# A change to a kernel

A Trainium2 kernel in raw Bass. Each change is traced through the code before it is run; then its result is given, and at the end why.

## The inputs

The reference program's inputs, by name, type and shape:

~~~text
L0_attn_a_x: float32 [16, 256, 128]
L0_attn_a_Wq: float32 [128, 128]
L0_attn_a_bq: float32 [128]
L0_attn_a_Wk: float32 [128, 128]
L0_attn_a_bk: float32 [128]
L0_attn_a_Wv: float32 [128, 128]
L0_attn_a_bv: float32 [128]
L0_attn_a_Wp: float32 [128, 128]
L0_attn_a_bp: float32 [128]
L0_attn_b_Wq: float32 [128, 128]
L0_attn_b_bq: float32 [128]
L0_attn_b_Wk: float32 [128, 128]
L0_attn_b_bk: float32 [128]
L0_attn_b_Wv: float32 [128, 128]
L0_attn_b_bv: float32 [128]
L0_attn_b_Wo: float32 [128, 128]
L0_attn_b_bo: float32 [128]
L0_attn_b_rel_emb: float32 [257, 8]
L0_ffn_gate_weight: float32 [8, 128]
L0_ffn_w1: float32 [8, 512, 128]
L0_ffn_b1: float32 [8, 512]
L0_ffn_w2: float32 [8, 128, 512]
L0_ffn_b2: float32 [8, 128]
~~~

## The kernel

This version passes the check below. Parts that the changes do not touch are left out, as marked.

~~~python
from contextlib import ExitStack
import concourse.bass as bass
from concourse import mybir
F32 = mybir.dt.float32
F16 = mybir.dt.float16
I32 = mybir.dt.int32
ALU = mybir.AluOpType
ACT = mybir.ActivationFunctionType
AX = mybir.AxisListType
P = 128
B, T, D = 16, 256, 128
NT = B * T
TILES = NT // P
HEADS, DH = 16, 8
G = 4
SLOTS = HEADS // G
KH = T // P
NB = 2
PAIRS = B // NB
GT = NB * T
QH = T // 2
QCOLS = NB * HEADS * QH
EXPERTS, HID = 8, 512
HC = HID // P
BLOCKS = NT // 512
GATED = 4 * 128 * 6
EPS = 1e-5
REL = 2 * T - 1
REL_MAX = 128
MROW = 24
MSCALE = 256.0
SCALE = float(DH) ** -0.5
ONE = 2
BLK = 10
# ... lines 35 to 45 left out
        self.ready = sem("ready")
# ... lines 47 to 68 left out
        self.qm = sem("qm")
# ... lines 70 to 93 left out
    def __init__(self, sem):
        self.cnt = sem("cnt")
        self.tot = sem("tot")
        self.step = sem("step")
        self.gate = sem("gate")
# ... lines 99 to 107 left out
        self.mm1 = sem("mm1")
        self.high = sem("high")
        self.gelu = sem("gelu")
        self.gated = sem("gated")
        self.b2_used = sem("b2_used")
        self.mm2 = sem("mm2")
        self.low = sem("low")
        self.begun = [self.gelu, self.gated, self.b2_used, self.mm2, self.low]
def network(nc, x, wa, wb, bias_a, bias_b, bv_a, bv_b, bp_a, bp_b, rel, masks, ident, gate, w1, b1, w2, b2, out):
    with ExitStack() as ctx:
        def sb(name, shape, dt):
            return ctx.enter_context(nc.sbuf_tensor(name, shape, dt))
# ... lines 120 to 143 left out
        share = sb("share", [P, 16384], F16)
        w1h, w1l, w2h, w2l = (share[:, 4096 * n:4096 * n + 4096] for n in range(4))
        qm = [share[:, 8192 * n:8192 * n + 8192] for n in range(2)]
# ... lines 147 to 185 left out
        ps = ctx.enter_context(nc.psum_tensor("ps", [P, 8, 512], F32))
        def region(u):
            return ps[:, 2 + u % 3, :]
        def sem(phase):
            return lambda name: ctx.enter_context(nc.semaphore(f"{phase}_{name}"))
        su = Setup(sem("setup"))
        LN = [LayerNorm(sem(f"ln{n}")) for n in range(4)]
        AT = [Attention(sem(f"attn{n}")) for n in "ab"]
        TH = [Threshold(sem(f"thr{n}")) for n in range(2)]
        FF = [Experts(sem(f"ffn{n}")) for n in range(2)]
        out_done = ctx.enter_context(nc.semaphore("out_done"))
        block = ctx.enter_context(nc.Block())
        def heads(cols, b, slot):
            return cols.rearrange("p (g b s q) -> p g b s q", g=G, b=NB, s=SLOTS)[:, :, b, slot, :]
        def since(eng, sem, n):
            if not isinstance(n, int) or n > 0:
                eng.wait_ge(sem, n)
        @block.sync
        def _(sp):
            for n in range(4):
                sp.dma_start(xs[:, 1024 * n:1024 * n + 1024], x[:, 1024 * n:1024 * n + 1024]).then_inc(su.x, 16)
            for dst, src in ((ident32, ident), (mask, masks), (qkb[0], bias_a), (qkb[1], bias_b), (bv[0], bv_a),
                             (bv[1], bv_b), (bp[0], bp_a), (bp[1], bp_b), (gt32, gate), (b1s, b1), (b2s, b2)):
                sp.dma_start(dst[:], src).then_inc(su.consts, 16)
            for dst, src in ((rawa, wa), (rawb, wb), (rawr, rel)):
                sp.dma_start(dst, src).then_inc(su.weights, 16)
            for s in FF:
                for sem in s.begun:
                    sp.sem_inc(sem, ONE)
            for a in range(2):
                s = AT[a]
                if a == 0:
                    for dst, src in ((raw1, w1), (raw2, w2)):
                        sp.dma_start(dst, src).then_inc(FF[0].raw, 16)
                with sp.Fori(0, PAIRS // 2) as i:
                    for k in range(4):
                        sp.wait_ge(s.m3h, 4 * i + k + 1)
                        dst = qm[k // 2][MROW:MROW + 1, k % 2 * QCOLS:(k % 2 + 1) * QCOLS]
                        sp.dma_start(dst.rearrange("p (k q) -> p k q", q=32), m3h[:]).then_inc(s.m_row, 16)
                if a == 1:
                    sp.wait_ge(s.s2, 32 * PAIRS)
                    for dst, src in ((raw1, w1), (raw2, w2)):
                        sp.dma_start(dst, src).then_inc(FF[1].raw, 16)
            sp.wait_ge(FF[1].gated, ONE + BLOCKS * EXPERTS)
            for n in range(4):
                sp.dma_start(out[:, 1024 * n:1024 * n + 1024], xs[:, 1024 * n:1024 * n + 1024]).then_inc(out_done, 16)
            sp.wait_ge(out_done, 64)
        QUERIES = range(4)
        KEYS_VALUES = range(4, 10)
        def beside(p, qh, projections, rel_on):
            t, pn = 2 * p + qh + 1, p + 1 + qh
            return [("relative", k, t) for k in range(16)] * rel_on + [("first", k, t) for k in range(16)] \
                + [("project", k, pn) for k in projections[:2]] + [("maxima", 0, t)] \
                + [("project", k, pn) for k in projections[2:]]
        def before(rel_on):
            return [("project", k, 0) for k in range(10)] + beside(0, -1, [], rel_on) + [("project", k, 1) for k in QUERIES]
        def portion(v, part, items, projections):
            early, late = len(projections[:2]), len(projections[2:])
            n = len(items) - early - late - 1
            if v < 6:
                c = 2 * v + part
                return range(n * c // 12, n * (c + 1) // 12 + (early + 1 if c == 11 else 0))
            n += early + 1
            return range(n + late * (v - 6) // 2, n + late * (v - 5) // 2) if part else []
        def bank(n):
            return ps[:, (0, 1, 5)[n % 3], :]
        def opening(work, count, first, rest):
            first(0)
            first(1)
            for n in (0, 1):
                rest(n)
                first(n + 2)
            for n in range(10):
                work(n)
            for n in range(2, 8):
                rest(n)
                if n < 6:
                    first(n + 2)
            for n in range(10, count):
                work(n)
        def closing(v, first, rest, lag):
            if v >= lag and v - lag < 7:
                first(v - lag)
            if v >= lag + 2:
                rest(v - lag - 2)
        def pe_setup(pe):
            pe.wait_ge(su.consts, 176)
            pe.wait_ge(su.weights, 48)
            for k in range(2 * BLK):
                raw = rawa if k < BLK else rawb
                if k == 0:
                    pe.wait_ge(su.binar, 1)
                if k >= 2:
                    pe.wait_ge(su.evac, k - 1)
                kk = k % BLK
                nc.tensor.transpose(ps[:, k % 2, 0:P], raw[:, kk * P:kk * P + P], ident32[:]).then_inc(su.tr, 1)
        def pe_ln(pe, s, after):
            banks = (0, 1) if after else (6, 7)
            def transposes(n):
                j = n % 2
                pe.wait_ge(s.normed, n + 1)
                pe.wait_ge(s.normed2, n + 1)
                since(pe, s.low, n - 1)
                for t in range(4):
                    m = nc.tensor.transpose(ps[:, banks[j], t * P:t * P + P], xn[after][:, j, t * P:t * P + P],
                                            ident32[:])
                m.then_inc(s.tr, 1)
            def logits(n):
                if not after:
                    return
                pe.wait_ge(s.low, n + 1)
                for t in range(4):
                    k = n * 4 + t
                    o = ps[:, 5, k * EXPERTS:(k + 1) * EXPERTS]
                    nc.tensor.matmul(o, xh[:, k * P:k * P + P], gth[:], start=True, stop=False)
                    nc.tensor.matmul(o, xh[:, k * P:k * P + P], gtl[:], start=False, stop=False)
                    m = nc.tensor.matmul(o, xl[:, k * P:k * P + P], gth[:], start=False, stop=True)
                m.then_inc(s.logit, 1)
            return transposes, logits
        def pe_attn(pe, a):
# ... lines 306 to 318 left out
            def prep(o, k, p):
                if k < 8:
# ... lines 321 to 323 left out
                    nc.tensor.matmul(o, wth[a][:, w], xl[:, tok], start=False, stop=False)
                    nc.tensor.matmul(o, wtl[a][:, w], xh[:, tok], start=False, stop=True).then_inc(s.proj, 1)
                else:
                    for j in range(2):
# ... lines 328 to 364 left out
            def max_transpose(o, t):
                pe.wait_ge(s.r2, t + 1)
                nc.tensor.transpose(o[:, 0:P], r2[:], ident32[:]).then_inc(s.rt, 1)
            def work(items, n, p, par, qh):
                if n >= 3:
                    left(*items[n - 3])
                kind, k, x = items[n]
                if kind == "project":
                    prep(bank(n), k, x)
                elif kind == "relative":
                    relative(bank(n), k, p, par, qh)
                elif kind == "first":
                    first_pass(bank(n), k, p, par, qh)
                else:
                    max_transpose(bank(n), x)
            def second_pass(v, t, par, qh):
# ... lines 381 to 385 left out
                for kh in range(KH):
# ... lines 387 to 389 left out
                    elif u >= 3:
                        pe.wait_ge(s.exp, 16 * t + u - 2)
                    scores(region(u), b, slot, kh, par, qh, True).then_inc(s.s2, 1)
            def pv(v, t, p, par):
                b, slot = v // 4, v % 4
# ... lines 395 to 412 left out
            def back_transpose(n):
                pe.wait_ge(s.a, n + 1)
                nc.tensor.transpose(ps[:, 7, 0:P], asb[:], ident32[:]).then_inc(s.at, 1)
            def project(n):
                pe.wait_ge(s.at_copy, n + 1)
                nc.tensor.matmul(ps[:, 7, 0:P], ats[:], wpt[a][:], start=True, stop=True).then_inc(s.pp, 1)
            def step(p, par, qh, projections, first=False, last=False):
                t = 2 * p + qh
                pn, parn, qn = (p, par, 1) if qh == 0 else (p + 1, 1 - par, 0)
                items = beside(p, qh, projections, rel_on)
                for v in range(8):
                    second_pass(v, t, par, qh)
                    if v == 0 and not last:
                        if qh == 0:
                            pe.wait_ge(s.evac, 8 * PAIRS if isinstance(p, int) and p == PAIRS - 1 else 8 * p + 12)
                        else:
                            pe.wait_ge(s.v_out, 4 * (p + 2))
                    for part in range(2):
                        if part == 0 and not first:
                            if v == 0:
                                pv(7, t - 1, p if qh else p - 1, par if qh else 1 - par)
                            if v == 1:
                                out_transpose(2 * t - 1)
                            if v == 2:
                                back_transpose(2 * t - 1)
                            if v == 3:
                                project(2 * t - 1)
                        if part == 0 and v == 5:
                            out_transpose(2 * t)
                        if part == 1 and v:
                            pv(v - 1, t, p, par)
                        if part == 1 and v == 6:
                            back_transpose(2 * t)
                        if part == 1 and v == 7:
                            project(2 * t)
                        for n in portion(v, part, items, projections) if not last else []:
                            work(items, n, pn, parn, qn)
                    if last:
                        closing(v, *next_ln, 1)
            items = before(rel_on)
            def begin(n):
                if n == 0:
                    pe.wait_ge(LN[2 * a].low, 1)
                if items[n] == ("project", 0, 1):
                    pe.wait_ge(LN[2 * a].low, 8)
                work(items, n, 0, 0, 0)
            next_ln = pe_ln(pe, LN[2 * a + 1], 1)
            opening(begin, len(items), *pe_ln(pe, LN[2 * a], 0))
            step(0, 0, 0, KEYS_VALUES, first=True)
            with pe.Fori(0, PAIRS // 2 - 1) as i:
                for par in range(2):
                    step(2 * i + par, par, 1, QUERIES)
                    step(2 * i + par + 1, 1 - par, 0, KEYS_VALUES)
            step(PAIRS - 2, 0, 1, [])
# ... lines 467 to 478 left out
        def pe_threshold(pe, s):
            pe.wait_ge(s.cnt, 1)
            nc.tensor.matmul(ps[:, 6, 0:1], ones16[:], cnt[:, 0:1], start=True, stop=True).then_inc(s.tot, 1)
            with pe.Fori(0, 15) as i:
                pe.wait_ge(s.cnt, 3 * i + 4)
                nc.tensor.matmul(ps[:, 6, 0:3], ones16[:], cnt[:], start=True, stop=True).then_inc(s.tot, 1)
            pe.wait_ge(s.cnt, 47)
            nc.tensor.matmul(ps[:, 6, 0:1], ones16[:], cnt[:, 0:1], start=True, stop=True).then_inc(s.tot, 1)
        def pe_ffn(pe, s, ln):
            def up(i, e):
                for c in range(HC):
                    n = HC * (EXPERTS * i + e) + c
                    since(pe, s.gelu, ONE + n - HC + 1)
                    w = slice(e * HID + c * P, e * HID + c * P + P)
                    tok = bass.ds(i * 512, 512)
                    nc.tensor.matmul(ps[:, c, :], w1h[:, w], xh[:, tok], start=True, stop=False)
                    nc.tensor.matmul(ps[:, c, :], w1h[:, w], xl[:, tok], start=False, stop=False)
                    nc.tensor.matmul(ps[:, c, :], w1l[:, w], xh[:, tok], start=False, stop=True).then_inc(s.mm1, 1)
            def down(i, e):
                n = EXPERTS * i + e
                hi, lo = ((hh, hl), (hh2, hl2))[e % 2]
                pe.wait_ge(s.low, ONE + HC * (n + 1))
                pe.wait_ge(s.high, HC * (n + 1))
                pe.wait_ge(s.gated, ONE + n - 1)
                for t in range(4):
                    for c in range(HC):
                        h = slice(c * 512 + t * P, c * 512 + t * P + P)
                        w = slice((e * HC + c) * P, (e * HC + c + 1) * P)
                        o = ps[:, 4 + e % 2, t * P:t * P + P]
                        nc.tensor.matmul(o, hi[:, h], w2h[:, w], start=c == 0, stop=False)
                        nc.tensor.matmul(o, hi[:, h], w2l[:, w], start=False, stop=False)
                        m = nc.tensor.matmul(o, lo[:, h], w2h[:, w], start=False, stop=c == HC - 1)
                m.then_inc(s.mm2, 1)
            def tokens(i, last):
                for e in range(1, EXPERTS + 1 - last):
                    up(i + e // EXPERTS, e % EXPERTS)
                    if e == 2:
                        pe.wait_ge(s.gst, i + 1)
                        pe.wait_ge(s.b2_used, ONE + i)
                        for t in range(4):
                            m = nc.tensor.transpose(ps[0:EXPERTS, 6, t * P:t * P + P],
                                                    gst[:, t * EXPERTS:(t + 1) * EXPERTS], ident32[:])
                        m.then_inc(s.gT, 1)
                    if e == 3:
                        pe.wait_ge(s.gTs, i + 1)
                        for t in range(4):
                            m = nc.tensor.matmul(ps[:, 7, t * P:t * P + P], gtt[:, t * P:t * P + P], b2s[:],
                                                 start=True, stop=True)
                        m.then_inc(s.b2, 1)
                    down(i, e - 1)
            pe.wait_ge(ln.low, 8)
            pe.wait_ge(ln.logit_out, 1)
            pe.wait_ge(s.w_high, 2)
            pe.wait_ge(s.w_low, 2)
            up(0, 0)
            with pe.Fori(0, BLOCKS - 1) as i:
                tokens(i, False)
            tokens(BLOCKS - 1, True)
            down(BLOCKS - 1, EXPERTS - 1)
        @block.tensor
        def _(pe):
            pe_setup(pe)
            pe.wait_ge(su.evac, 2 * BLK)
            pe.wait_ge(su.split, 1)
            pe_attn(pe, 0)
            pe_threshold(pe, TH[0])
            pe_ffn(pe, FF[0], LN[1])
            pe_attn(pe, 1)
            pe_threshold(pe, TH[1])
            pe_ffn(pe, FF[1], LN[3])
        def act_columns(act, s, k, tiles):
            act.wait_ge(s.col, k + 1)
            nc.scalar.activation(lnv[:, 3, tiles], lnv[:, 2, tiles], ACT.Sqrt).then_inc(s.sqrt, 1)
            act.wait_ge(s.cols, k + 1)
        def act_ln(act, s, after):
            banks = (0, 1) if after else (6, 7)
            def normalise(n):
                since(act, s.tr, n - 1)
                for t in range(2, 4):
                    k = n * 4 + t
                    m = nc.scalar.activation(xn[after][:, n % 2, t * P:t * P + P], xs[:, k * P:k * P + P], ACT.Identity,
                                             bias=lnv[:, 3, k:k + 1], scale=lnv[:, 7, k:k + 1])
                m.then_inc(s.normed2, 1)
            def high(n):
                act.wait_ge(s.tr, n + 1)
                nc.scalar.activation(xh[:, n * 512:n * 512 + 512], ps[:, banks[n % 2], :], ACT.Copy).then_inc(s.high, 1)
            return normalise, high
        def act_attn(act, a):
            s = AT[a]
            rel_on = a == 1
            def evacuate(o, k, p):
                act.wait_ge(s.proj, 8 * p + k + 1)
                since(act, s.split, 8 * p + k - 3)
                nc.scalar.activation(x32[:, k % 4, :], o, ACT.Identity, bias=qkb[a][:, k:k + 1])\
                  .then_inc(s.evac, 1)
            def relative_high(o, u, t, qh):
# ... lines 575 to 581 left out
                nc.scalar.activation(dst, src, ACT.Copy).then_inc(s.e_high, 1)
            def work(items, n, qh):
                kind, k, x = items[n]
                if kind == "project" and k < 8:
                    evacuate(bank(n), k, x)
                elif kind == "relative":
                    relative_high(bank(n), k, x, qh)
# ... lines 589 to 595 left out
            def out_copy(n):
                act.wait_ge(s.pv, 4 * (n + 1))
                since(act, s.ot, n)
                nc.scalar.activation(osb[:], ps[:, 6, :], ACT.Copy).then_inc(s.o_copy, 1)
            def back_copy(n):
                act.wait_ge(s.at, n + 1)
                nc.scalar.activation(ats[:], ps[:, 7, 0:P], ACT.Copy).then_inc(s.at_copy, 1)
            def step(p, par, qh, projections, first=False, last=False):
                t = 2 * p + qh
                items = beside(p, qh, projections, rel_on)
                for v in range(8):
                    exponential(v, t)
                    if not first:
                        if v == 0:
                            out_copy(2 * t - 1)
                        if v == 2:
                            back_copy(2 * t - 1)
                    for part in range(2):
                        if part == 1 and v == 4:
                            out_copy(2 * t)
                        if part == 1 and v == 6:
                            back_copy(2 * t)
                        for n in portion(v, part, items, projections) if not last else []:
                            work(items, n, 1 - qh)
                    if last:
                        if v == 0:
                            act_columns(act, LN[2 * a + 1], 0, slice(0, TILES - 4))
                        closing(v, *next_ln, 0)
            items = before(rel_on)
            next_ln = act_ln(act, LN[2 * a + 1], 1)
            act_columns(act, LN[2 * a], 0, slice(0, TILES))
            opening(lambda n: work(items, n, 0), len(items), *act_ln(act, LN[2 * a], 0))
            step(0, 0, 0, KEYS_VALUES, first=True)
            with act.Fori(0, PAIRS // 2 - 1) as i:
                for par in range(2):
                    step(2 * i + par, par, 1, QUERIES)
                    step(2 * i + par + 1, 1 - par, 0, KEYS_VALUES)
            step(PAIRS - 2, 0, 1, [])
            step(PAIRS - 1, 1, 0, [])
            step(PAIRS - 1, 1, 1, [], last=True)
            out_copy(4 * PAIRS - 1)
            back_copy(4 * PAIRS - 1)
            next_ln[1](6)
            act_columns(act, LN[2 * a + 1], 1, slice(TILES - 4, TILES))
            for stage in next_ln:
                stage(7)
        def act_ffn(act, s):
            def gelu(i, e):
                for c in range(HC):
                    n = HC * (EXPERTS * i + e) + c
                    act.wait_ge(s.mm1, n + 1)
                    since(act, s.low, ONE + n - HC + 1)
                    nc.scalar.activation(h32[:, c * 512:c * 512 + 512], ps[:, c, :], ACT.Gelu_apprx_tanh,
                                         bias=b1s[:, e * HC + c:e * HC + c + 1]).then_inc(s.gelu, 1)
            gelu(0, 0)
            with act.Fori(0, BLOCKS - 1) as i:
                for e in range(1, EXPERTS + 1):
                    gelu(i + e // EXPERTS, e % EXPERTS)
            for e in range(1, EXPERTS):
                gelu(BLOCKS - 1, e)
        @block.scalar
        def _(act):
            act.wait_ge(su.weights, 48)
            act.wait_ge(su.ones, 5)
            nc.scalar.activation(sg, rawa, ACT.Sign).then_inc(su.sign, 1)
            for a in range(2):
                act_attn(act, a)
                act.wait_ge(FF[a].raw, 32)
                act.wait_ge(AT[a].s2, 32 * PAIRS)
                nc.scalar.activation(w1h, raw1, ACT.Copy).then_inc(FF[a].w_high, 1)
                nc.scalar.activation(w2h, raw2, ACT.Copy).then_inc(FF[a].w_high, 1)
                act_ffn(act, FF[a])
        def dve_setup(v):
            nc.vector.memset(vp[0][:], 0.0).then_inc(su.ones, 1)
            nc.vector.memset(vp[1][:], 0.0).then_inc(su.ones, 1)
            nc.vector.memset(ones16[:], 1.0).then_inc(su.ones, 1)
            v.wait_ge(su.ones, 3)
            for n in range(2):
                nc.vector.memset(vp[n][:].rearrange("p (n c) -> p n c", c=32)[:, :, 8:9], 1.0).then_inc(su.ones, 1)
            v.wait_ge(su.x, 64)
            with v.Fori(0, 4) as i:
                for k in range(8):
                    statistics(8 * i + k, LN[0])
            v.wait_ge(su.weights, 48)
            v.wait_ge(su.consts, 176)
            nc.vector.tensor_copy(ident16[:], ident32[:]).then_inc(su.alpha, 1)
            nc.vector.tensor_reduce(alpha[:], rawa.rearrange("p (n c) -> p n c", c=P), AX.X, ALU.add,
                                    apply_absolute_value=True).then_inc(su.alpha, 1)
            v.wait_ge(su.alpha, 2)
            nc.vector.tensor_scalar(alpha[:], alpha[:], 1.0 / D, None, ALU.mult).then_inc(su.alpha, 1)
            v.wait_ge(su.sign, 1)
            v.wait_ge(su.alpha, 3)
            nc.vector.tensor_tensor(sg, sg, rawa, ALU.subtract).then_inc(su.alpha, 1)
            v.wait_ge(su.alpha, 4)
            nc.vector.tensor_tensor(rawa, rawa, sg, ALU.add).then_inc(su.alpha, 1)
            v.wait_ge(su.alpha, 5)
            blocks = rawa.rearrange("p (n c) -> p n c", c=P)
            nc.vector.tensor_tensor(blocks, blocks, alpha[:].unsqueeze(2).broadcast_to([P, BLK, P]), ALU.mult)\
              .then_inc(su.binar, 1)
            for k in range(2 * BLK):
                a, kk = k // BLK, k % BLK
                v.wait_ge(su.tr, k + 1)
                src = ps[:, k % 2, 0:P]
                if kk < 9:
                    w = slice(kk * P, kk * P + P)
                    nc.vector.tensor_copy(wth[a][:, w], src).then_inc(su.alpha, 1)
                    v.wait_ge(su.alpha, 6 + 9 * a + kk)
                    nc.vector.tensor_tensor(wtl[a][:, w], src, wth[a][:, w], ALU.subtract).then_inc(su.evac, 1)
                else:
                    nc.vector.tensor_copy(wpt[a][:], src).then_inc(su.evac, 1)
            n = 5 + 18
            for hi, lo, raw in ((gth, gtl, gt32[:]),):
                nc.vector.tensor_copy(hi[:], raw).then_inc(su.alpha, 1)
                n += 1
                v.wait_ge(su.alpha, n)
                nc.vector.tensor_tensor(lo[:], raw, hi[:], ALU.subtract).then_inc(su.alpha, 1)
                n += 1
            nc.vector.tensor_copy(tmp16[:, 0:REL], rawr).then_inc(su.alpha, 1)
            n += 1
            v.wait_ge(su.alpha, n)
            nc.vector.scalar_tensor_tensor(out=relh[:], in0=tmp16[:, 0:REL], scalar=mask[:, 1:2], in1=rawr,
                                           op0=ALU.mult, op1=ALU.add).then_inc(su.split, 1)
        def statistics(k, s):
            nc.vector.bn_stats(stats[:, bass.ds(k, 1), :].rearrange("p a b -> p (a b)"), xs[:, bass.ds(k * P, P)])\
              .then_inc(s.stats, 1)
        def dve_columns(v, s, k, tiles):
            v.wait_ge(s.stats, tiles.stop)
            n = [11 * k]
            def link(m):
                n[0] += 1
                m.then_inc(s.rstd, 1)
                v.wait_ge(s.rstd, n[0])
            me, ve, mo, vo = (stats[:, tiles, j] for j in (1, 2, 4, 5))
            c = [lnv[:, j, tiles] for j in range(8)]
            link(nc.vector.tensor_tensor(c[0], me, mo, ALU.add))
            link(nc.vector.tensor_tensor(c[1], me, mo, ALU.subtract))
            link(nc.vector.tensor_tensor(c[4], ve, vo, ALU.add))
            link(nc.vector.tensor_scalar(c[0], c[0], 0.5, None, ALU.mult))
            link(nc.vector.tensor_tensor(c[1], c[1], c[1], ALU.mult))
            link(nc.vector.tensor_scalar(c[4], c[4], 1.0 / D, EPS, ALU.mult, ALU.add))
            nc.vector.scalar_tensor_tensor(out=c[2], in0=c[1], scalar=0.25, in1=c[4], op0=ALU.mult, op1=ALU.add)\
              .then_inc(s.col, 1)
            v.wait_ge(s.sqrt, k + 1)
            link(nc.vector.reciprocal(c[5], c[3]))
            v.wait_ge(s.col, k + 1)
            link(nc.vector.tensor_tensor(c[6], c[5], c[5], ALU.mult))
            link(nc.vector.tensor_tensor(c[6], c[6], c[2], ALU.mult))
            link(nc.vector.tensor_scalar(c[6], c[6], -0.5, 1.5, ALU.mult, ALU.add))
            link(nc.vector.tensor_tensor(c[7], c[6], c[5], ALU.mult))
            nc.vector.scalar_tensor_tensor(out=c[3], in0=c[0], scalar=-1.0, in1=c[7], op0=ALU.mult, op1=ALU.mult)\
              .then_inc(s.cols, 1)
        def dve_ln(v, s, after):
            banks = (0, 1) if after else (6, 7)
            def normalise(n):
                since(v, s.tr, n - 1)
                for t in range(2):
                    k = n * 4 + t
                    m = nc.vector.tensor_scalar(xn[after][:, n % 2, t * P:t * P + P], xs[:, k * P:k * P + P],
                                                lnv[:, 0, k:k + 1], lnv[:, 7, k:k + 1], ALU.subtract, ALU.mult)
                m.then_inc(s.normed, 1)
            def low(n):
                v.wait_ge(s.high, n + 1)
                nc.vector.tensor_tensor(xl[:, n * 512:n * 512 + 512], ps[:, banks[n % 2], :],
                                        xh[:, n * 512:n * 512 + 512], ALU.subtract).then_inc(s.low, 1)
            return normalise, low
        def dve_attn(v, a):
# ... lines 762 to 793 left out
            def reduce(o, w, t):
# ... lines 795 to 797 left out
                nc.vector.tensor_reduce(dst, o.rearrange("p (g q k) -> p g q k", g=G, k=32), AX.X, ALU.max,
                                        apply_transpose=True).then_inc(s.s1_used, 1)
                if w == 15:
                    v.wait_ge(s.s1_used, 16 * (t + 1))
                    nc.vector.tensor_tensor(r2[:], rmax[:, 0, :], rmax[:, 1, :], ALU.max).then_inc(s.r2, 1)
            def maxima(o, t):
                v.wait_ge(s.rt, t + 1)
                nc.vector.tensor_reduce(m3[:], o[:, 0:P].rearrange("p (k q) -> p q k", k=4), AX.X, ALU.max)\
                  .then_inc(s.m3, 1)
                v.wait_ge(s.m3, t + 1)
                nc.vector.tensor_scalar(m3h[:], m3[:], -1.0 / MSCALE, None, ALU.mult).then_inc(s.m3h, 1)
            def work(items, n, par, qh):
                kind, k, x = items[n]
                if kind == "project":
                    prep(bank(n), k, x, par)
                elif kind == "relative":
                    relative_low(bank(n), k, x, qh)
                elif kind == "first":
                    reduce(bank(n), k, x)
                else:
                    maxima(bank(n), x)
# ... lines 819 to 825 left out
            def residual(n, tile):
                v.wait_ge(s.pp, n + 1)
                xc = xs[:, bass.ds(tile * P, P)]
                nc.vector.tensor_tensor(xc, xc, ps[:, 7, 0:P], ALU.add).then_inc(s.x_new, 1)
            def after(n, tile):
                v.wait_ge(s.x_new, n + 1)
                statistics(tile, LN[2 * a + 1])
            def step(p, par, qh, projections, first=False, last=False):
                t = 2 * p + qh
                items = beside(p, qh, projections, rel_on)
                for c in range(8):
                    if not first:
                        if c == 1:
                            normalise(2 * t - 1)
                        if c == 3:
                            residual(2 * t - 1, 4 * (p if qh else p - 1) + 2 + (1 - qh))
                        if c in (1, 4):
                            after(2 * t - 2 + c // 4, 4 * (p if qh else p - 1) + c // 2 + (1 - qh))
                    if c == 5:
                        normalise(2 * t)
                    for part in range(2):
                        row = list(portion(c, part, items, projections)) if not last else []
                        if projections and row and items[row[-1]][0] == "maxima":
                            row[-2:] = reversed(row[-2:])
                        for n in row:
                            work(items, n, par if qh else 1 - par, 1 - qh)
                    if last:
                        if c == 0:
                            v.wait_ge(s.qm, 8 * PAIRS)
                            dve_columns(v, LN[2 * a + 1], 0, slice(0, TILES - 4))
                        closing(c, *next_ln, 0)
                    if c == 7:
                        residual(2 * t, 4 * p + qh)
            items = before(rel_on)
            next_ln = dve_ln(v, LN[2 * a + 1], 1)
            dve_columns(v, LN[2 * a], 0, slice(0, TILES))
            opening(lambda n: work(items, n, items[n][2], 0), len(items), *dve_ln(v, LN[2 * a], 0))
            v.wait_ge(s.bias, 4)
            step(0, 0, 0, KEYS_VALUES, first=True)
            with v.Fori(0, PAIRS // 2 - 1) as i:
                for par in range(2):
                    step(2 * i + par, par, 1, QUERIES)
                    step(2 * i + par + 1, 1 - par, 0, KEYS_VALUES)
# ... lines 869 to 877 left out
            for stage in next_ln:
                stage(7)
            v.wait_ge(LN[2 * a + 1].logit, 8)
            nc.vector.tensor_copy(lg[:], ps[:, 5, 0:TILES * EXPERTS]).then_inc(LN[2 * a + 1].logit_out, 1)
        def dve_threshold(v, s):
            n = [0]
            def link(m):
                n[0] += 1
                m.then_inc(s.step, 1)
                v.wait_ge(s.step, n[0])
            neg, sgn, need, kth, reached = (tv[:, k:k + 1] for k in range(5))
            digits = tv[:, 5:8]
            have, got = ti[:, 0:1], ti[:, 1:2]
            cand, place, nxt = ti[:, 2:5], ti[:, 5:8], ti[:, 8:11]
            total = NT * EXPERTS
            nc.vector.tensor_scalar(junk[0], lg[:], 0.0, 0.0, ALU.is_lt, ALU.add, accum_out=cnt[:, 0:1]).then_inc(s.cnt, 1)
            v.wait_ge(s.tot, 1)
            link(nc.vector.tensor_scalar(neg, ps[:, 6, 0:1], float(GATED), None, ALU.is_ge))
            link(nc.vector.tensor_scalar(sgn, neg, -2.0, 1.0, ALU.mult, ALU.add))
            link(nc.vector.tensor_scalar(need, neg, float(2 * GATED - total - 1), float(total - GATED + 1),
                                         ALU.mult, ALU.add))
            link(nc.vector.tensor_scalar(zt, lg[:], sgn, None, ALU.mult))
            link(nc.vector.memset(have, 0))
            for k in range(3):
                link(nc.vector.memset(tv[:, 5 + k:6 + k], float((k + 1) * 2 ** 29)))
            link(nc.vector.tensor_copy(cand, digits))
            base = n[0]
            with v.Fori(0, 5) as i:
                for r in (3 * i, 3 * i + 1, 3 * i + 2):
                    v.wait_ge(s.step, base + 7 * r)
                    for k in range(3):
                        nc.vector.tensor_scalar(junk[k], zt, cand[:, k:k + 1].bitcast(F32), 0.0, ALU.is_ge, ALU.add,
                                                accum_out=cnt[:, k:k + 1]).then_inc(s.cnt, 1)
                    nc.vector.tensor_scalar(place, digits, 0.25, None, ALU.mult).then_inc(s.step, 1)
                    v.wait_ge(s.step, base + 7 * r + 1)
                    nc.vector.tensor_tensor(nxt, place, have.broadcast_to([P, 3]), ALU.bitwise_or).then_inc(s.step, 1)
                    v.wait_ge(s.tot, r + 2)
                    nc.vector.tensor_scalar(flags[:], ps[:, 6, 0:3], need, 0.0, ALU.is_ge, ALU.add, accum_out=reached)\
                      .then_inc(s.step, 1)
                    v.wait_ge(s.step, base + 7 * r + 3)
                    nc.vector.tensor_scalar(got, reached, digits[:, 0:1], None, ALU.mult).then_inc(s.step, 1)
                    v.wait_ge(s.step, base + 7 * r + 4)
                    nc.vector.tensor_tensor(cand, nxt, got.broadcast_to([P, 3]), ALU.bitwise_or).then_inc(s.step, 1)
                    nc.vector.tensor_tensor(have, have, got, ALU.bitwise_or).then_inc(s.step, 1)
                    nc.vector.tensor_scalar(digits, digits, 0.25, None, ALU.mult).then_inc(s.step, 1)
            n[0] = base + 7 * 15
            v.wait_ge(s.step, n[0])
            nc.vector.tensor_scalar(junk[0], zt, cand[:, 1:2].bitcast(F32), 0.0, ALU.is_ge, ALU.add,
                                    accum_out=cnt[:, 0:1]).then_inc(s.cnt, 1)
            v.wait_ge(s.tot, 17)
            link(nc.vector.tensor_scalar(got, ps[:, 6, 0:1], need, None, ALU.is_ge))
            link(nc.vector.tensor_tensor(have, have, got, ALU.bitwise_or))
            link(nc.vector.tensor_scalar(kth, have.bitcast(F32), sgn, None, ALU.mult))
            nc.vector.scalar_tensor_tensor(out=lg[:], in0=lg[:], scalar=kth, in1=lg[:], op0=ALU.is_ge, op1=ALU.mult)\
              .then_inc(s.gate, 1)
            v.wait_ge(s.gate, 1)
        def dve_ffn(v, s, ln):
            def split(i, e):
                n = EXPERTS * i + e
                hi, lo = ((hh, hl), (hh2, hl2))[e % 2]
                v.wait_ge(s.mm2, ONE + n - 1)
                for c in range(HC):
                    v.wait_ge(s.high, HC * n + c + 1)
                    w = slice(c * 512, c * 512 + 512)
                    nc.vector.tensor_tensor(lo[:, w], h32[:, w], hi[:, w], ALU.subtract).then_inc(s.low, 1)
            def gated(i, e):
                v.wait_ge(s.mm2, ONE + EXPERTS * i + e + 1)
                v.wait_ge(s.gated, ONE + EXPERTS * i + e)
                if e == 0:
                    v.wait_ge(s.gst, i + 1)
                if e == 3:
                    v.wait_ge(s.b2_used, ONE + i + 1)
                for t in range(4):
                    xc = xs[:, bass.ds(i * 512 + t * P, P)]
                    m = nc.vector.scalar_tensor_tensor(out=xc, in0=ps[:, 4 + e % 2, t * P:t * P + P],
                                                       scalar=gst[:, t * EXPERTS + e:t * EXPERTS + e + 1], in1=xc,
                                                       op0=ALU.mult, op1=ALU.add)
                m.then_inc(s.gated, 1)
                if e == EXPERTS - 1 and ln:
                    v.wait_ge(s.gated, ONE + EXPERTS * (i + 1))
                    for t in range(4):
                        statistics(4 * i + t, ln)
            def tokens(i, last):
                v.wait_ge(s.gated, ONE + EXPERTS * i)
                nc.vector.tensor_copy(gst, lg[:, bass.ds(i * 32, 32)]).then_inc(s.gst, 1)
                for e in range(1, EXPERTS + 1 - last):
                    split(i + e // EXPERTS, e % EXPERTS)
                    if e == 2:
                        v.wait_ge(s.gT, i + 1)
                        nc.vector.tensor_copy(gtt, ps[0:EXPERTS, 6, :]).then_inc(s.gTs, 1)
                    gated(i, e - 1)
                    if e == 3:
                        v.wait_ge(s.b2, i + 1)
                        v.wait_ge(s.gated, ONE + EXPERTS * i + 3)
                        xc = xs[:, bass.ds(i * 512, 512)]
                        nc.vector.tensor_tensor(xc, xc, ps[:, 7, :], ALU.add).then_inc(s.b2_used, 1)
            split(0, 0)
            with v.Fori(0, BLOCKS - 1) as i:
                tokens(i, False)
            tokens(BLOCKS - 1, True)
            gated(BLOCKS - 1, EXPERTS - 1)
        @block.vector
        def _(v):
            dve_setup(v)
            dve_attn(v, 0)
            v.wait_ge(LN[1].logit_out, 1)
            dve_threshold(v, TH[0])
            dve_ffn(v, FF[0], LN[2])
            v.wait_ge(FF[0].gated, ONE + BLOCKS * EXPERTS)
            dve_attn(v, 1)
            v.wait_ge(LN[3].logit_out, 1)
            dve_threshold(v, TH[1])
            dve_ffn(v, FF[1], None)
        @block.gpsimd
        def _(pool):
            nc.gpsimd.memset(zero32[:], 0.0).then_inc(su.ready, 1)
            nc.gpsimd.memset(zero16[:], 0.0).then_inc(su.ready, 1)
            for a in range(2):
                s = AT[a]
                if a:
                    pool.wait_ge(FF[0].mm2, ONE + BLOCKS * EXPERTS)
                nc.gpsimd.memset(share[:], 0.0).then_inc(su.ready, 1)
                pool.wait_ge(su.ready, 3 + a)
                def blocks(p, par):
                    since(pool, s.s2, 32 * (p - 1))
                    pool.wait_ge(s.split, 8 * p + SLOTS)
                    for qh in range(2):
                        for g in range(G):
                            rows = slice(32 * g, 32 * g + 32)
                            o = qh * QCOLS + g * QCOLS // G
                            for b in range(NB):
                                src = qs[rows, :].rearrange("p (s b h q) -> p s b h q", s=SLOTS, b=NB, h=2)[:, :, b, qh, :]
                                dst = qm[par][rows, o + b * SLOTS * QH:o + (b + 1) * SLOTS * QH].rearrange(
                                    "p (s q) -> p s q", s=SLOTS)
                                m = nc.gpsimd.tensor_tensor(
                                    dst, src, zero16[rows, :].unsqueeze(2).broadcast_to([32, SLOTS, QH]), ALU.add)
                            if g == 0:
                                nc.gpsimd.memset(qm[par][rows, o + QCOLS // G:o + QCOLS], 0.0)
                            m.then_inc(s.qm, 1)
                blocks(0, 0)
                pool.wait_ge(LN[2 * a].normed, 8)
                pool.wait_ge(LN[2 * a].normed2, 8)
                pool.wait_ge(s.qm, 8)
                for n in range(4):
                    xc = xs[:, 1024 * n:1024 * n + 1024].rearrange("p (t c) -> p t c", c=P)
                    nc.gpsimd.tensor_tensor(xc, xc, bp[a][:].unsqueeze(1).broadcast_to([P, 8, P]), ALU.add)\
                      .then_inc(s.bias, 1)
                pool.wait_ge(s.bias, 4)
                blocks(1, 1)
                with pool.Fori(1, PAIRS // 2) as i:
                    blocks(2 * i, 0)
                    blocks(2 * i + 1, 1)
                pool.wait_ge(FF[a].w_high, 2)
                nc.gpsimd.tensor_tensor(w1l, raw1, w1h, ALU.subtract).then_inc(FF[a].w_low, 1)
                nc.gpsimd.tensor_tensor(w2l, raw2, w2h, ALU.subtract).then_inc(FF[a].w_low, 1)
                f = FF[a]
                with pool.Fori(0, BLOCKS) as i:
                    for e in range(EXPERTS):
                        n = EXPERTS * i + e
                        hi = (hh, hh2)[e % 2]
                        pool.wait_ge(f.mm2, ONE + n - 1)
                        for c in range(HC):
                            w = slice(c * 512, c * 512 + 512)
                            pool.wait_ge(f.gelu, ONE + HC * n + c + 1)
                            nc.gpsimd.tensor_tensor(hi[:, w], h32[:, w], zero32[:].broadcast_to([P, 512]), ALU.add)\
                              .then_inc(f.high, 1)
def kernel(**inputs):
# ... lines 1045 to 1048 left out
    def heads_rows(w):
        n = w.shape[1]
        r = w.reshape(SLOTS, G, DH, n)
        z = np.zeros((SLOTS, G, DH, n), w.dtype)
        return np.concatenate([r, r, r, z], axis=2).reshape(SLOTS, P, n).transpose(1, 0, 2)
    def weights(pre, last):
        q, k, v, p = (g[f"{pre}_W{n}"] for n in ("q", "k", "v", last))
        blocks = [heads_rows(q), heads_rows(k), v[:, None, :], p[:, None, :]]
        return np.ascontiguousarray(np.concatenate(blocks, axis=1).reshape(P, BLK * P))
    def qk_bias(pre):
        q = heads_rows(g[f"{pre}_bq"][:, None])[:, :, 0]
        k = heads_rows(g[f"{pre}_bk"][:, None])[:, :, 0].copy()
        k[MROW, :] = MSCALE
        return np.ascontiguousarray(np.concatenate([q, k], axis=1))
# ... lines 1063 to 1066 left out
    rel = np.tile(np.concatenate([rel, rel, rel, np.zeros_like(rel)], axis=0), (G, 1))
    arrays = {
# ... lines 1069 to 1071 left out
        "bv_a": np.tile(g["L0_attn_a_bv"][None, :], (P, 1)), "bv_b": np.tile(g["L0_attn_b_bv"][None, :], (P, 1)),
        "bp_a": np.tile(g["L0_attn_a_bp"][None, :], (P, 1)), "bp_b": np.tile(g["L0_attn_b_bo"][None, :], (P, 1)),
# ... lines 1074 to 1082 left out
    for name in list(arrays):
        arrays[name] = np.ascontiguousarray(arrays[name])
        args.append(nc.dram_tensor(name, arrays[name].shape, F32, kind="ExternalInput").ap())
    args.append(nc.dram_tensor("out", (P, NT), F32, kind="ExternalOutput").ap())
# ... lines 1087 to 1091 left out
~~~

## The check

Each version is built for the chip and then run in the instruction-level simulator with its race detector on. The run must end, and the outputs must be finite and agree with the reference within bounds. A version can fail by a data race, a semaphore race, a deadlock, NaN or inf, wrong values, a read of memory that it has not written, or a refusal by the build. The simulator fills memory that was never written with NaN and refuses most reads of bytes that still belong to an earlier tile. The race detector takes semaphore waits and drains, with what follows from them, as order. Queue order serves between TensorE's matmuls and transposes, except in the row-tile case below; on another engine it does not order a compute instruction's write after an earlier compute instruction's read, whatever the distance. It also counts as data races, when nothing orders them, two engines on one PSUM bank and 32-partition quadrant, reads included; two matmuls from different row tiles of one tiling mode into one bank and quadrant; and two Pool instructions in which different Q7 cores both read or both write the same 16 partitions, the cores being counted from each operand's start partition. A wait on an engine's compute instruction covers its earlier compute instructions. Most reads of SBUF or PSUM bytes last written under another tensor's name are refused, padding included.

## Change 1, to the kernel above

~~~diff
--- before.py
+++ after.py
@@ -249,20 +249,34 @@
             return range(n + late * (v - 6) // 2, n + late * (v - 5) // 2) if part else []
         def bank(n):
             return ps[:, (0, 1, 5)[n % 3], :]
-        def opening(work, count, first, rest):
-            first(0)
-            first(1)
-            for n in (0, 1):
-                rest(n)
-                first(n + 2)
+        def opening(a, work, count, first, rest, last_columns):
+            if a == 0:
+                for n in (0, 1):
+                    first(n)
+                for n in (0, 1):
+                    rest(n)
+                    first(n + 2)
             for n in range(10):
                 work(n)
-            for n in range(2, 8):
-                rest(n)
-                if n < 6:
-                    first(n + 2)
+            if a == 0:
+                for n in range(2, 8):
+                    rest(n)
+                    if n < 6:
+                        first(n + 2)
+            else:
+                last_columns()
+                first(7)
+                rest(7)
             for n in range(10, count):
                 work(n)
+        def between(e, first, rest):
+            if e >= 5:
+                rest(2 * e - 10)
+                rest(2 * e - 9)
+            if e >= 4:
+                first(2 * e - 8)
+                if e < 7:
+                    first(2 * e - 7)
         def closing(v, first, rest, lag):
             if v >= lag and v - lag < 7:
                 first(v - lag)
@@ -457,7 +471,7 @@
                     pe.wait_ge(LN[2 * a].low, 8)
                 work(items, n, 0, 0, 0)
             next_ln = pe_ln(pe, LN[2 * a + 1], 1)
-            opening(begin, len(items), *pe_ln(pe, LN[2 * a], 0))
+            opening(a, begin, len(items), *pe_ln(pe, LN[2 * a], 0), lambda: None)
             step(0, 0, 0, KEYS_VALUES, first=True)
             with pe.Fori(0, PAIRS // 2 - 1) as i:
                 for par in range(2):
@@ -484,7 +498,7 @@
                 nc.tensor.matmul(ps[:, 6, 0:3], ones16[:], cnt[:], start=True, stop=True).then_inc(s.tot, 1)
             pe.wait_ge(s.cnt, 47)
             nc.tensor.matmul(ps[:, 6, 0:1], ones16[:], cnt[:, 0:1], start=True, stop=True).then_inc(s.tot, 1)
-        def pe_ffn(pe, s, ln):
+        def pe_ffn(pe, s, ln, next_ln):
             def up(i, e):
                 for c in range(HC):
                     n = HC * (EXPERTS * i + e) + c
@@ -511,6 +525,9 @@
                 m.then_inc(s.mm2, 1)
             def tokens(i, last):
                 for e in range(1, EXPERTS + 1 - last):
+                    if last and next_ln and e >= 5:
+                        next_ln[0](2 * e - 10)
+                        next_ln[0](2 * e - 9)
                     up(i + e // EXPERTS, e % EXPERTS)
                     if e == 2:
                         pe.wait_ge(s.gst, i + 1)
@@ -535,6 +552,8 @@
                 tokens(i, False)
             tokens(BLOCKS - 1, True)
             down(BLOCKS - 1, EXPERTS - 1)
+            if next_ln:
+                next_ln[0](6)
         @block.tensor
         def _(pe):
             pe_setup(pe)
@@ -542,10 +561,10 @@
             pe.wait_ge(su.split, 1)
             pe_attn(pe, 0)
             pe_threshold(pe, TH[0])
-            pe_ffn(pe, FF[0], LN[1])
+            pe_ffn(pe, FF[0], LN[1], pe_ln(pe, LN[2], 0))
             pe_attn(pe, 1)
             pe_threshold(pe, TH[1])
-            pe_ffn(pe, FF[1], LN[3])
+            pe_ffn(pe, FF[1], LN[3], None)
         def act_columns(act, s, k, tiles):
             act.wait_ge(s.col, k + 1)
             nc.scalar.activation(lnv[:, 3, tiles], lnv[:, 2, tiles], ACT.Sqrt).then_inc(s.sqrt, 1)
@@ -623,8 +642,10 @@
                         closing(v, *next_ln, 0)
             items = before(rel_on)
             next_ln = act_ln(act, LN[2 * a + 1], 1)
-            act_columns(act, LN[2 * a], 0, slice(0, TILES))
-            opening(lambda n: work(items, n, 0), len(items), *act_ln(act, LN[2 * a], 0))
+            if a == 0:
+                act_columns(act, LN[0], 0, slice(0, TILES))
+            opening(a, lambda n: work(items, n, 0), len(items), *act_ln(act, LN[2 * a], 0),
+                    lambda: act_columns(act, LN[2], 1, slice(TILES - 4, TILES)))
             step(0, 0, 0, KEYS_VALUES, first=True)
             with act.Fori(0, PAIRS // 2 - 1) as i:
                 for par in range(2):
@@ -639,7 +660,7 @@
             act_columns(act, LN[2 * a + 1], 1, slice(TILES - 4, TILES))
             for stage in next_ln:
                 stage(7)
-        def act_ffn(act, s):
+        def act_ffn(act, s, next_ln):
             def gelu(i, e):
                 for c in range(HC):
                     n = HC * (EXPERTS * i + e) + c
@@ -653,6 +674,12 @@
                     gelu(i + e // EXPERTS, e % EXPERTS)
             for e in range(1, EXPERTS):
                 gelu(BLOCKS - 1, e)
+                if next_ln:
+                    if e == 4:
+                        act_columns(act, LN[2], 0, slice(0, TILES - 4))
+                    between(e, *next_ln)
+            if next_ln:
+                next_ln[1](6)
         @block.scalar
         def _(act):
             act.wait_ge(su.weights, 48)
@@ -664,7 +691,7 @@
                 act.wait_ge(AT[a].s2, 32 * PAIRS)
                 nc.scalar.activation(w1h, raw1, ACT.Copy).then_inc(FF[a].w_high, 1)
                 nc.scalar.activation(w2h, raw2, ACT.Copy).then_inc(FF[a].w_high, 1)
-                act_ffn(act, FF[a])
+                act_ffn(act, FF[a], None if a else act_ln(act, LN[2], 0))
         def dve_setup(v):
             nc.vector.memset(vp[0][:], 0.0).then_inc(su.ones, 1)
             nc.vector.memset(vp[1][:], 0.0).then_inc(su.ones, 1)
@@ -858,8 +885,10 @@
                         residual(2 * t, 4 * p + qh)
             items = before(rel_on)
             next_ln = dve_ln(v, LN[2 * a + 1], 1)
-            dve_columns(v, LN[2 * a], 0, slice(0, TILES))
-            opening(lambda n: work(items, n, items[n][2], 0), len(items), *dve_ln(v, LN[2 * a], 0))
+            if a == 0:
+                dve_columns(v, LN[0], 0, slice(0, TILES))
+            opening(a, lambda n: work(items, n, items[n][2], 0), len(items), *dve_ln(v, LN[2 * a], 0),
+                    lambda: dve_columns(v, LN[2], 1, slice(TILES - 4, TILES)))
             v.wait_ge(s.bias, 4)
             step(0, 0, 0, KEYS_VALUES, first=True)
             with v.Fori(0, PAIRS // 2 - 1) as i:
@@ -931,7 +960,7 @@
             nc.vector.scalar_tensor_tensor(out=lg[:], in0=lg[:], scalar=kth, in1=lg[:], op0=ALU.is_ge, op1=ALU.mult)\
               .then_inc(s.gate, 1)
             v.wait_ge(s.gate, 1)
-        def dve_ffn(v, s, ln):
+        def dve_ffn(v, s, ln, next_ln):
             def split(i, e):
                 n = EXPERTS * i + e
                 hi, lo = ((hh, hl), (hh2, hl2))[e % 2]
@@ -971,23 +1000,29 @@
                         v.wait_ge(s.gated, ONE + EXPERTS * i + 3)
                         xc = xs[:, bass.ds(i * 512, 512)]
                         nc.vector.tensor_tensor(xc, xc, ps[:, 7, :], ALU.add).then_inc(s.b2_used, 1)
+                    if last and ln:
+                        if e == 4:
+                            dve_columns(v, ln, 0, slice(0, TILES - 4))
+                        between(e, *next_ln)
             split(0, 0)
             with v.Fori(0, BLOCKS - 1) as i:
                 tokens(i, False)
             tokens(BLOCKS - 1, True)
             gated(BLOCKS - 1, EXPERTS - 1)
+            if ln:
+                next_ln[1](6)
         @block.vector
         def _(v):
             dve_setup(v)
             dve_attn(v, 0)
             v.wait_ge(LN[1].logit_out, 1)
             dve_threshold(v, TH[0])
-            dve_ffn(v, FF[0], LN[2])
+            dve_ffn(v, FF[0], LN[2], dve_ln(v, LN[2], 0))
             v.wait_ge(FF[0].gated, ONE + BLOCKS * EXPERTS)
             dve_attn(v, 1)
             v.wait_ge(LN[3].logit_out, 1)
             dve_threshold(v, TH[1])
-            dve_ffn(v, FF[1], None)
+            dve_ffn(v, FF[1], None, None)
         @block.gpsimd
         def _(pool):
             nc.gpsimd.memset(zero32[:], 0.0).then_inc(su.ready, 1)
@@ -995,10 +1030,10 @@
             for a in range(2):
                 s = AT[a]
                 if a:
-                    pool.wait_ge(FF[0].mm2, ONE + BLOCKS * EXPERTS)
-                nc.gpsimd.memset(share[:], 0.0).then_inc(su.ready, 1)
-                pool.wait_ge(su.ready, 3 + a)
-                def blocks(p, par):
+                    pool.wait_ge(FF[0].mm1, BLOCKS * EXPERTS * HC)
+                nc.gpsimd.memset(qm[0], 0.0).then_inc(su.ready, 1)
+                pool.wait_ge(su.ready, 3 + 2 * a)
+                def blocks(p, par, fresh=False):
                     since(pool, s.s2, 32 * (p - 1))
                     pool.wait_ge(s.split, 8 * p + SLOTS)
                     for qh in range(2):
@@ -1011,19 +1046,23 @@
                                     "p (s q) -> p s q", s=SLOTS)
                                 m = nc.gpsimd.tensor_tensor(
                                     dst, src, zero16[rows, :].unsqueeze(2).broadcast_to([32, SLOTS, QH]), ALU.add)
-                            if g == 0:
+                            if g == 0 and not fresh:
                                 nc.gpsimd.memset(qm[par][rows, o + QCOLS // G:o + QCOLS], 0.0)
                             m.then_inc(s.qm, 1)
-                blocks(0, 0)
+                blocks(0, 0, True)
+                pool.wait_ge(s.qm, 8)
+                if a:
+                    pool.wait_ge(FF[0].mm2, ONE + BLOCKS * EXPERTS)
+                nc.gpsimd.memset(qm[1], 0.0).then_inc(su.ready, 1)
                 pool.wait_ge(LN[2 * a].normed, 8)
                 pool.wait_ge(LN[2 * a].normed2, 8)
-                pool.wait_ge(s.qm, 8)
                 for n in range(4):
                     xc = xs[:, 1024 * n:1024 * n + 1024].rearrange("p (t c) -> p t c", c=P)
                     nc.gpsimd.tensor_tensor(xc, xc, bp[a][:].unsqueeze(1).broadcast_to([P, 8, P]), ALU.add)\
                       .then_inc(s.bias, 1)
                 pool.wait_ge(s.bias, 4)
-                blocks(1, 1)
+                pool.wait_ge(su.ready, 4 + 2 * a)
+                blocks(1, 1, True)
                 with pool.Fori(1, PAIRS // 2) as i:
                     blocks(2 * i, 0)
                     blocks(2 * i + 1, 1)
~~~

### Trace

1. Hunks in order.
 - `opening` takes `a` and `last_columns`. For a=1 it keeps only work(0..9), `last_columns`, `first(7)`, `rest(7)`, then the remaining work.
 - `between(e, first, rest)` is new.
 - PE calls the new `opening`. `pe_ffn` gets `next_ln`: transposes(0..5) come before `up` at e=5,6,7 of the last block, and transposes(6) after `down(7,7)`. These use PSUM banks 6 and 7.
 - ACT and DVE put `act_columns`/`dve_columns` for tiles 0..28 at e==4 and LN[2] normalise/high/low inside the last block. These touch lnv, xn[0], xh, xl and banks 6 and 7.
 - Pool's `share` memset becomes a qm[0] memset gated by FF[0].mm1 and a later qm[1] memset gated by FF[0].mm2. `su.ready` thresholds become 3+2a and 4+2a. `blocks` gains `fresh`, which skips the row-0..31 memset.

2. Do the counts of `between` cover every block once? e=4 gives first(0), first(1). e=5 gives rest(0), rest(1), first(2), first(3). e=6 gives rest(2), rest(3), first(4), first(5). e=7 gives rest(4), rest(5), first(6). `next_ln[1](6)` and the opening's first(7), rest(7) complete 0..7. On PE, `next_ln[0]` gives 0,1 / 2,3 / 4,5 / 6, then 7 in the opening, and `rest` (logits) returns at once because after=0. All eight appear in order.

3. Can these wait in a ring? DVE at e=4 waits stats>=28. Blocks 0..6 gave 4 each, so 28 is reached. ACT passes gelu(7,4), waits col>=1, then increments `sqrt`, which DVE awaits. PE at e=5 waits normed>=2 and normed2>=2, both produced at e=4 without needing up(7,5). ACT high(0), after gelu(7,5), waits tr>=1, already issued before up(7,5). DVE low(0) waits high>=1. PE at e=6 waits normed>=4 and low>=2 at most, both from the e=5 groups. PE transposes(6) wants normed>=7 and low>=5, both from the e=7 group, which needs mm2 of down(7,6), issued earlier. In the opening DVE waits stats>=32, given by gated(7,7). No ring.

4. Column counts: one call of `dve_columns` links 6 + 1 + 4 = 11 times, and `n = [11 * k]` starts the second call at 11. col, sqrt and cols are 1 then 2. These match.

5. Is xh overwritten while `up` still reads it? high(0..6) writes blocks 0..6. ACT has by then waited mm1 for up(7,5) or later, and TensorE matmuls complete in program order, so the reads of blocks 0..6 are over. high(7) follows gelu(7,7), hence up(7,7). xl is written by DVE after `s.high`, so the same chain covers it.

6. Banks 6 and 7: `gT` transposes fill bank 6 at e==2. DVE's copy increments gTs, for which PE waits at e==3, before transposes(0). Bank 7 is read by DVE's `b2_used` add at e==3. transposes(1) waits normed>=2, a later DVE instruction, which covers it. The 512-column slices fit one bank.

7. Pool: mm1 is not in `begun`, so its final count is 8*8*4 = 256, as waited. qm[0] is share[0:8192], which is w1h and w1l, read only by `up`. qm[1] holds w2h and w2l, and waits mm2 >= 2+64. `ready` runs 1,2,3,4,5,6, with waits 3,4 for a=0 and 5,6 for a=1. The skipped memset in `fresh` covers columns the whole memset just zeroed, and a wait stands between. The m_row DMA into row 24 comes only after m3h. These close.

8. What did the old `begin(0)` wait carry? `pe.wait_ge(LN[2 * a].low, 1)` with a=1 used to need `dve_columns` over all 32 tiles. That needed statistics(28..31), issued by gated(7,7), so low>=1 implied that DVE had finished reading banks 4 and 5. Now low(0) is issued at e=5 of the last block, before gated(7,7). The wait remains, but its meaning is gone.

9. Which banks does PE write next? After `down(7,7)`, whose output is `ps[:, 4 + e % 2, ...]` = bank 5, PE does transposes(6) and enters pe_attn(1): begin(0), begin(1), begin(2). `bank(n)` gives 0, 1, 5. Banks 0 and 1 were last read by gelu(7,7) at latest. `down(7,7)` waited `s.low` ONE+256, which comes from DVE splits behind `high` behind `gelu`, so those two are ordered.

10. Bank 5 at n=2: the DVE reader is gated(7,7), four `scalar_tensor_tensor` with `in0=ps[:, 4 + e % 2, ...]`, e=7. Which wait does PE make on it? transposes(6) waits normed>=7. normalise(6) is in between(7), before `gated(BLOCKS - 1, EXPERTS - 1)`. It also waits low>=5, and low(4) is in between(7) too. normed2 is from ACT, which does not wait on gated(7,7). begin(0) waits low>=1, long met. begin(2) matches neither condition. In `work`, `left` runs only for n>=3. So no printed wait covers gated(7,7).

11. Could unseen lines close it? Lines 321 to 323 in `prep` precede the second matmul with start=False, so they must hold at least the definitions of `w` and `tok` and the start=True matmul, leaving no line for a wait if each takes one. Lines 306 to 318 are left out and are not guessed at; `left` does not run at n=2. The PE block calls pe_attn(1) directly after pe_ffn. The old kernel needed no other wait there, since low>=1 did the job.

12. How large is the window? gated(7,7) cannot start before mm2 from `down(7,7)`. After that PE has only transposes(6) and six projection matmuls before bank 5. The Trainium skill's PSUM page says two engines on one bank and quadrant at once raise a collision and nothing arbitrates. Even with luck in time, the detector finds the DVE read and the PE write unordered. start=True would also overwrite the last expert's results before they are added.

13. Remaining: the storage of xn[0] is in left-out declarations, so whether it shares bytes with an FFN buffer cannot be told. The bias add of Pool still waits normed>=8 and normed2>=8, so xs is read first. DVE waits `FF[0].gated` before attention, but that guards DVE only.

14. Weighing: deadlock, counts, xh/xl, share and banks 6/7 close. The bank 5 write by project(2) of attention b against the reads of gated(7,7) stays open on every schedule, because the early low>=1 no longer implies the end of the FFN. The forecast is a data race on PSUM bank 5.

Verdict before the run: it fails with a data race (chance of passing: 7 in 100).

### Result

The version failed with a data race.

~~~text
PsumBankConflict: PSUM bank conflict (core 0): DVE READ(ps) and the earlier PE WRITE(ps) both use PSUM bank 5, partitions 0-31, and nothing orders them: the earlier instruction is PE instruction #6170 and engine DVE is only synchronized with PE instructions through #6157.
Prior Instruction I-3581 :  PE Matmult out=[dt.float32@ps_set+2560:[[4096, 128], [1, 512]]] in=[dt.float16@xh_set:[[4096, 128], [1, 512]], dt.float16@wtlb_set+256:[[1152, 128], [1, 128]]] start_tensor_calc=False stop_tensor_calc=True tile_size=(128, 128) tile_position=(0, 0)  update:S[attnb_proj]++1
Current Instruction I-14234 : DVE TensorScalarPtr wait:S[ffn0_gated]>=65 out=[dt.float32@xs_set+3584:[[4096, 128], [1, 128]]] in=[dt.float32@ps_set+2560:[[4096, 128], [1, 128]], dt.float32@big_set+10247:[[16384, 128], [1, 1]], dt.float32@xs_set+3584:[[4096, 128], [1, 128]]] op0=AluOpType.mult reverse0=False op1=AluOpType.add reverse1=False apply_transpose=False is_tensor_scalar_addr=False is_scalar_tensor_tensor=True is_tensor_tensor_scan=False negate_second_output=False 
~~~

## Trying a fix

Steps 8 to 10 found this. DVE I-14234, the gated(7,7) read of bank 5, and PE I-3581, the attnb_proj matmul with wtlb, are unordered, since low>=1 now precedes gated(7,7). PE needs ffn0_gated at 66; at begin(0) that restores the old order for every projection.

~~~diff
--- before.py
+++ after.py
@@ -468,4 +468,6 @@
                 if n == 0:
                     pe.wait_ge(LN[2 * a].low, 1)
+                    if a:
+                        pe.wait_ge(FF[0].gated, ONE + BLOCKS * EXPERTS)
                 if items[n] == ("project", 0, 1):
                     pe.wait_ge(LN[2 * a].low, 8)
~~~

The count 2+64 is reached only by the last instruction of gated(7,7), so all its bank 5 reads precede every attention matmul, and ACT's evacuations follow through proj. No ring arises: gated(7,7) needs down(7,7), already issued, and earlier DVE work needs nothing from begin(0). The DVE wait on 66 already exists. The remaining risk is a hidden overlap in left-out declarations, such as xn[0] with an FFN buffer, which this wait would not order. Chance of passing: 84 in 100.

The patched version passed the check.

The run confirms that with this wait the check meets no fault; the patched version was not run on a chip. The patch cures the fault but adds more order than bank 5 needs: at `begin(0)` it also holds the projections k=0 and k=1 in banks 0 and 1, giving up their overlap with `gated(7,7)`. For bank 5 alone the wait could stand at n=2, the first attention write to it. That placement rests on left-out lines: the declaration of `x32`, which ACT's first evacuations write, is not printed, so an overlap of it with what `gated(7,7)` reads cannot be ruled out from the code shown. The early normalisation stays.

## Why change 1 failed

The rule is the check's: two engines on one PSUM bank and quadrant need an order, reads included. Before the change, `low` at 1 needed `dve_columns` over all 32 tiles, hence the statistics that `gated(7,7)` issues after its reads. That chain protected bank 5.

A chip could be harmed too (not run). The Trainium skill's PSUM page says such overlap is not arbitrated, raises a collision error and mostly gives the reader wrong data. A PE write that comes first replaces the last expert's product.

The trace in hindsight. The trace's forecast was right, by the true cause. Step 8 decided it by asking what the old `low` wait had carried; step 10 then ran through the remaining printed PE waits before bank 5. Recounted against the code: 11 links, 256 for `mm1`, `normed>=7`, `low>=5`, `ready` 1 to 6, six matmuls before bank 5. Two slips leave the verdict untouched. Step 1 gives the first columns call as tiles 0..28, but `slice(0, TILES - 4)` is tiles 0..27. Step 7 says that w1h and w1l are read only by `up`, but Pool also reads `w1h` to make `w1l`; that read is over before any `up`, since PE waits `w_low`. Step 11 leaned on left-out lines of `prep`; the message settles that doubt, since the PE write ran before the DVE read and nothing orders the two, so no unseen wait held PE back. Step 13 left the storage of `xn[0]` open; the patched version shares that layout and passed the same check. The trace named no second fault, and the run of the patched version showed none.

To carry over. When work of a later phase is moved ahead into the end of an earlier one, list what each wait on that work's semaphore used to imply. Then check the first reuse of every PSUM bank and shared buffer against the earlier phase's last accesses to it.
